# A change to a kernel

A Trainium2 kernel in raw Bass. Each change is traced through the code before it is run; then its result is given, and at the end why.

## The inputs

The reference program's inputs, by name, type and shape:

~~~text
L0_attn_x: float32 [16, 256, 128]
L0_attn_W: float32 [128, 384]
L0_ffn_router_w: float32 [8, 128]
L0_ffn_rg: float32 [8, 128, 512]
L0_ffn_ru: float32 [8, 128, 512]
L0_ffn_rd: float32 [8, 512, 128]
L0_ffn_sg: float32 [128, 1024]
L0_ffn_su: float32 [128, 1024]
L0_ffn_sd: float32 [1024, 128]
L1_attn_in_proj_weight: float32 [384, 128]
L1_attn_in_proj_bias: float32 [384]
L1_attn_out_proj_weight: float32 [128, 128]
L1_attn_out_proj_bias: float32 [128]
L1_ffn_w_red: float32 [128, 16]
L1_ffn_wg: float32 [8, 16]
L1_ffn_w1: float32 [8, 128, 512]
L1_ffn_b1: float32 [8, 512]
L1_ffn_w2: float32 [8, 512, 128]
L1_ffn_b2: float32 [8, 128]
~~~

## The kernel

This version passes the check below. Parts that the changes do not touch are left out, as marked.

~~~python
from contextlib import ExitStack
import numpy as np
import concourse.bass as bass
import concourse.mybir as mybir
F32 = mybir.dt.float32
BF16 = mybir.dt.bfloat16
I32 = mybir.dt.int32
U32 = mybir.dt.uint32
ALU = mybir.AluOpType
ACT = mybir.ActivationFunctionType
AX = mybir.AxisListType.X
P = 128
BATCH, SEQ, D = 16, 256, 128
T = BATCH * SEQ
NT = T // P
QT = SEQ // P
LN_EPS = 1e-5
# ... lines 18 to 24 left out
GT = 4
NG = NT // GT
BIG = 3e38
NH, HD = 16, 8
# ... lines 29 to 37 left out
FULL = 4
CLAMPED = 9
# ... lines 40 to 46 stand in the diff
NO_TOKEN = 1 << 20
W_ALL = 2 * I1 + I1 // P + D
EXP_LAG = 25
COMBINE_0, COMBINE_1, STATS, VARIANCE, NORM, TURN, HT, QKV, QK_COPY, VALUES = -41, -40, -39, -38, -33, -30, -29, -26, -25, -19
SPLIT_MAX_0, SPLIT_MAX_1, TURN_MAX, COPY_MAX = NH + 1, NH + 2, NH + 4, NH + 5
# ... lines 52 to 59 stand in the diff
        bits = int(np.array(rest, np.float32).view(np.uint32))
        bits = (bits + 0x7FFF + ((bits >> 16) & 1)) & 0xFFFF0000
        part = np.array(bits, np.uint32).view(np.float32)
        parts.append(float(part))
# ... lines 64 to 67 left out
STRIP = [sum(BIAS_PARTS[:h]) for h in range(FULL)] + [sum(BIAS_PARTS[FULL:h]) for h in range(FULL, CLAMPED)]
def bias_from(h, k):
    return 0 if h < FULL else (P * k + int(MAX_BIAS / SLOPES[h]) + 1) // 2 * 2
def batch_at(slot, offset):
    c, r = divmod(slot - offset, NH)
    return c if r == 0 and 0 <= c < BATCH else None
# ... lines 74 to 76 left out
def alive(b, n):
    return not isinstance(b, int) or 0 <= b < n
def pipelined(eng, step, n, lag, peel=2, places=2, ahead=0):
    for b in range(peel):
        step(b, b % places)
    with eng.Fori(peel // places, (n - ahead) // places) as i:
        for k in range(places):
            step(places * i + k, k)
    for b in range(n - ahead, n + lag):
        step(b, b % places)
# ... lines 87 to 90 left out
def _build(nc, t, ctx):
    def sb(name, shape, dt=F32):
        return ctx.enter_context(nc.sbuf_tensor(name, shape, dt))
# ... lines 94 to 100 stand in the diff
    var = sb("var", [P, NT])
    rstd = sb("rstd", [P, NT])
    ln_tmp = sb("ln_tmp", [P, 4, NT])
    token_no = sb("token_no", [P, NT])
    minus_half = sb("minus_half", [P, NT])
# ... lines 106 to 113 left out
    rt = [sb(f"rt{k}", [P, NT, E0])[:] for k in range(6)]
    rs = [sb(f"rs{k}", [P, NT])[:] for k in range(8)]
# ... lines 116 to 124 left out
    bo = sb("bo", [P, D])
    w_redT = sb("w_redT", [GD, D])
    wgT = sb("wgT", [GD, E1])
    wg_all = sb("wg_all", [P, E1, GD])
    w_gate = sb("w_gate", [P, E1])
    inv_norm = sb("inv_norm", [P, E1])
# ... lines 131 to 138 stand in the diff
    back_row = sb("back_row", [P, E0, CT, 1], U32)
# ... lines 140 to 146 stand in the diff
        n = int(np.prod(shape[1:])) * (2 if dt == BF16 else 4) // 4
        a = arena[:, used[0]:used[0] + n]
        used[0] += n
        assert used[0] <= ARENA, used
        if dt != F32:
            a = a.bitcast(dt)
        if len(shape) > 2:
            names = "abcde"[:len(shape) - 1]
            a = a.rearrange(f"p ({' '.join(names)}) -> p {' '.join(names)}",
                            **{n: m for n, m in zip(names[1:], shape[2:])})
        return a
# ... lines 158 to 211 left out
    oTu = carve([P, NH // HG, SEQ])
    rinv3 = carve([P, QT, NH])
# ... lines 214 to 219 stand in the diff
    rel = carve([P, SEQ + P])
# ... lines 221 to 224 left out
    one_row = carve([P, SEQ], BF16)
# ... lines 226 to 236 stand in the diff
    gj = carve([P, 2, I1 // P, P])
# ... lines 238 to 243 left out
    const_done = sem("const_done")
    stats_done = sem("stats_done")
    var_done = sem("var_done")
    rstd_done = sem("rstd_done")
# ... lines 248 to 306 left out
    h3_done = sem("h3_done")
# ... lines 308 to 311 left out
    qk3_done = sem("qk3_done")
# ... lines 313 to 325 left out
    max_rows_done = sem("max_rows_done")
# ... lines 327 to 335 left out
    o3_done = sem("o3_done")
# ... lines 337 to 344 stand in the diff
    prefill5 = sem("prefill5")
    sq_done = sem("sq_done")
    norm_root = sem("norm_root")
    gate_mm = sem("gate_mm")
    gate_done = sem("gate_done")
    h5_done = sem("h5_done")
    tr5 = sem("tr5")
    h5T_done = sem("h5T_done")
    router5_mm = sem("router5_mm")
    less_done = sem("less_done")
    exp5_done = sem("exp5_done")
# ... lines 356 to 363 stand in the diff
    trj = sem("trj")
# ... lines 365 to 370 left out
    stored = [sem(f"stored{k}") for k in range(2)]
    xg_dram = nc.dram_tensor("xg_rows", (SLOTS + 2 * T, ID_ROW), F32).ap()
    back_dram = nc.dram_tensor("back_rows", (2 * T, D), F32).ap()
    sorted_dram = nc.dram_tensor("sorted_rows", (TILES * P, ROW), F32).ap()
    out_rows = t["out"].rearrange("b s d -> (b s) d")
    part_dram = nc.dram_tensor("qk_parts", (2, 2, PARTS, P, SEQ), BF16).ap()
    def wait_apart(eng, *waits):
        for s, v in waits:
            eng.wait_ge(s, v)
            eng.sem_inc(waits_met, 1)
# ... lines 381 to 386 left out
    def _(sp):
# ... lines 388 to 398 left out
        for dst, src in ((w_redT[:], t["w_redT"]), (wgT[:], t["wgT"]), (wg_all[:], t["wg"].partition_broadcast(P))):
            sp.dma_start(dst, src).then_inc(gate_in, 16)
        sp.wait_ge(empty_set, 2)
        sp.dma_start(sorted_dram.rearrange("(p n) d -> p n d", p=P),
                     empty_row[:].unsqueeze(1).to_broadcast([P, TILES, ROW])).then_inc(prefill5, 16)
        sp.dma_start(xg_dram[0:SLOTS].rearrange("(p n) d -> p n d", p=P),
                     empty_row[:, 0:ID_ROW].unsqueeze(1).to_broadcast([P, SLOTS // P, ID_ROW])).then_inc(prefill, 16)
        sp.dma_start(back_dram.rearrange("(p n) d -> p n d", p=P),
                     empty_row[:, 0:D].unsqueeze(1).to_broadcast([P, 2 * T // P, D])).then_inc(prefill, 16)
# ... lines 408 to 428 left out
        def replicate(c):
            wait_apart(sp, (parts_done, c + 1), *([(qk3_in[(c - 2) % RING], 192 * ((c - 2) // RING + 1))] if c >= 2 else []))
            sp.dma_start(part_dram[c % 2].rearrange("w a p t -> p (w a) t"), part.rearrange("p w a t -> p (w a) t")).then_inc(parts_out[c % 2], 16)
            wait_apart(sp, (parts_out[c % 2], 16 * (c // 2 + 1)), *([(st3_mm, NH * (c - RING + 1))] if c >= RING else []))
# ... lines 433 to 443 left out
        def send_max(c):
            wait_apart(sp, (max_rows_done, c + 1))
            sp.dma_start(qs[MROW:KALL, c % RING], max_rows[0:PARTS * NH, c % 2]).then_inc(max_in[c % 2], 16)
# ... lines 447 to 451 left out
        for r in range(RING):
            for dst, first, src in ((qs, LIN, q_row), (qs, LIN + PARTS, slope_rows), (ks, LIN, slope_rows),
                                    (ks, LIN + PARTS, k_row), (ks, MROW, one_row)):
                sp.dma_start(dst[first:first + PARTS, r], src[0:PARTS * NH]).then_inc(rows_in, 16)
# ... lines 456 to 466 left out
        sp.wait_ge(st3_mm, NH * BATCH)
# ... lines 468 to 471 left out
        def sorted_rows(j, p):
# ... lines 473 to 483 stand in the diff
        nc.gpsimd.memset(keep[:], 1.0).then_inc(const_zero, 1)
        nc.gpsimd.memset(minus_half[:], -0.5).then_inc(const_zero, 1)
        pool.wait_ge(const_zero, 3)
        nc.gpsimd.affine_select(out=ident[:], in_=ident[:], compare_op=ALU.not_equal, fill=1.0, base=0,
                                pattern=[[-1, P]], channel_multiplier=1).then_inc(const_done, 1)
        nc.gpsimd.affine_select(out=keep[:], in_=keep[:], compare_op=ALU.is_ge, fill=0.0, base=0,
                                pattern=[[-P, QT], [1, SEQ]], channel_multiplier=-1).then_inc(const_done, 1)
        def rsqrt(n):
            pool.wait_ge(var_done, n + 1)
            nc.gpsimd.tensor_tensor(rstd[:], var[:], minus_half[:], ALU.pow).then_inc(rstd_done, 1)
# ... lines 494 to 502 left out
        nc.gpsimd.iota(spare_slot[:], pattern=[[2 * P, NT], [1, 2]], base=SLOTS, channel_multiplier=2,
                       allow_small_or_imprecise_dtypes=True).then_inc(const_done, 1)
# ... lines 505 to 507 left out
        nc.gpsimd.memset(half[:], 0.5)
        nc.gpsimd.iota(tile_no[:], pattern=[[1, TILES], [0, E1]], base=0, channel_multiplier=0,
# ... lines 510 to 515 stand in the diff
        nc.gpsimd.memset(slope_row[:], 0.0).then_inc(slope_set, 1)
        pool.wait_ge(slope_set, 1)
        for h in range(FULL, NH):
# ... lines 519 to 521 left out
        nc.gpsimd.tensor_copy(ident_b[:], ident[:]).then_inc(slope_set, 1)
        rsqrt(1)
        pool.wait_ge(ms_done, 1)
        nc.gpsimd.tensor_tensor(r_rms, r_rms, minus_half[:], ALU.pow).then_inc(rms_done, 1)
        def keep_rows(g, p):
# ... lines 527 to 532 stand in the diff
                    pool.wait_ge(sent[k], 32 * i)
                nc.gpsimd.tensor_copy(send_rows[:, k, :, 0:D], xf[:, bass.ds(4 * i + k, 1), :].to_broadcast([P, 2, D]))
# ... lines 535 to 537 left out
            for k in range(4):
                for j in range(2):
                    nc.gpsimd.indirect_dma_start(out=xg_dram, out_offset=bass.IndirectOffsetOnAxis(ap=send_slot[:, k, j:j + 1], axis=0),
                                                 in_=send_rows[:, k, j, :], in_offset=None).then_inc(sent[k], 16)
# ... lines 542 to 551 left out
        def bias_strips():
            pool.wait_ge(slope_in, 16)
            strip(nc.gpsimd.iota(rel, pattern=[[1, SEQ + P]], base=-P, channel_multiplier=-1, allow_small_or_imprecise_dtypes=True))
            for h in range(CLAMPED):
                rest, rest2, n = bias_r, bias_f, BIAS_PARTS[h]
                if h < FULL:
                    parts = [strip_a[:, STRIP[h] + a, :] for a in range(n)]
                    f, r, src = bias_f, bias_r, rel
                    strip(nc.gpsimd.tensor_scalar(f, src, SLOPES[h], MAX_BIAS, ALU.mult, ALU.min))
                else:
                    parts = [strip_b[:, STRIP[h] + a, :] for a in range(n)]
# ... lines 563 to 575 left out
            nc.gpsimd.tensor_scalar(slope_rows[0:n], one_row[0:n], slope_col[:, 0:1], None, ALU.mult).then_inc(rows_set, 1)
# ... lines 577 to 593 left out
        def root(c):
            pool.wait_ge(var3_done, c + 1)
            nc.gpsimd.tensor_tensor(rstd3[:, c % 2], mv[:, c % 2, :, 2], minus_half[:, 0:QT], ALU.pow).then_inc(rstd3_done, 1)
        def parts(c):
            wait_apart(pool, (qk3_done, c + 1), *([(parts_out[(c - 1) % 2], 16 * ((c - 1) // 2 + 1))] if c >= 1 else []))
            nc.gpsimd.tensor_copy(part[:, :, 0, :], qkf).then_inc(split, 1)
            wait_apart(pool, (split, 3 * c + 1))
            nc.gpsimd.tensor_tensor(qkf, qkf, part[:, :, 0, :], ALU.subtract).then_inc(split, 1)
            wait_apart(pool, (split, 3 * c + 2))
# ... lines 603 to 627 stand in the diff
                                         in_=rj[:, p, :], in_offset=None, bounds_check=T - 1,
# ... lines 629 to 638 stand in the diff
    def eo_count(e, p):
        return 8 * CT * (e - p)
    @block.vector
    def _(dve):
        def link(ins):
            chain[0] += 1
            ins.then_inc(dve_chain, 1)
            dve.wait_ge(dve_chain, chain[0])
        def norm_stats():
            m0, m1 = stats[:, :, 1], stats[:, :, 4]
            v0, v1 = stats[:, :, 2], stats[:, :, 5]
            link(nc.vector.tensor_tensor(ln_tmp[:, 0, :], m0, m1, ALU.add))
            nc.vector.tensor_scalar(mean[:], ln_tmp[:, 0, :], 0.5, None, ALU.mult)
            link(nc.vector.tensor_tensor(ln_tmp[:, 1, :], m0, m1, ALU.subtract))
            link(nc.vector.tensor_tensor(ln_tmp[:, 2, :], ln_tmp[:, 1, :], ln_tmp[:, 1, :], ALU.mult))
            nc.vector.tensor_tensor(ln_tmp[:, 3, :], v0, v1, ALU.add)
            link(nc.vector.tensor_scalar(ln_tmp[:, 2, :], ln_tmp[:, 2, :], D / 4.0, None, ALU.mult))
            link(nc.vector.tensor_tensor(ln_tmp[:, 3, :], ln_tmp[:, 2, :], ln_tmp[:, 3, :], ALU.add))
            nc.vector.tensor_scalar(var[:], ln_tmp[:, 3, :], 1.0 / D, LN_EPS, ALU.mult,
                                    ALU.add).then_inc(var_done, 1)
# ... lines 659 to 667 left out
        dve.wait_ge(rstd_done, 1)
        dve.wait_ge(const_done, 2)
# ... lines 670 to 713 left out
        dve.wait_ge(rstd_done, 2)
# ... lines 715 to 717 left out
        nc.vector.tensor_scalar(r_rms, ln_tmp[:, 0, :], RMS_EPS, None, ALU.add).then_inc(ms_done, 1)
# ... lines 719 to 743 left out
        def ranks(out, counted):
# ... lines 745 to 747 left out
            for e in range(E0):
                last = nc.vector.tensor_tensor_scan(upto[:, :, e], ones_t[:], totals[:, :, e], 0.0, ALU.mult, ALU.add)
# ... lines 750 to 755 stand in the diff
        logits, rest, rank = rt[0], rt[1], rt[2]
        link(nc.vector.tensor_tensor(logits, bank[6][:, 0:256].rearrange("p (t e) -> p t e", e=E0),
                                     r_rms.unsqueeze(2).to_broadcast([P, NT, E0]), ALU.mult))
        first_max(logits, 0, oh[:, 0], rs[0], rs[1])
        link(nc.vector.scalar_tensor_tensor(out=rest, in0=oh[:, 0], scalar=-BIG, in1=logits, op0=ALU.mult, op1=ALU.add))
# ... lines 761 to 766 stand in the diff
        weight = rk[0]
        nc.vector.tensor_copy(weight[:, :, 0], rs[7])
        link(nc.vector.tensor_tensor(weight[:, :, 1], rs[5], rs[7], ALU.mult))
# ... lines 770 to 780 left out
        link(nc.vector.tensor_tensor(goes, goes, spare_slot[:], ALU.subtract))
        link(nc.vector.tensor_tensor(goes, goes, fits, ALU.mult))
# ... lines 783 to 788 stand in the diff
                dve.wait_ge(down_mm, free)
            nc.vector.tensor_tensor(out, sil[:, k, 0:out.shape[1]], bank[4 + k][:, 0:out.shape[1]], ALU.mult).then_inc(hid_done, 1)
        def shared(g, p):
            for c in range(8):
# ... lines 793 to 795 left out
                if c == 4 and alive(d, NG):
                    dve.wait_ge(down_mm, d + 1)
                    xs = x[:, bass.ds(GT * d, GT), :]
                    nc.vector.tensor_tensor(xs, bank[6 + q][:].rearrange("p (j d) -> p j d", d=D), xs, ALU.add).then_inc(down_read, 1)
        pipelined(dve, shared, NG, 1, 4)
        def routed(s, p):
            e, q = s - 1, 1 - p
            for k in range(8):
                if alive(e, E0):
                    c, half = k // 2, k % 2
# ... lines 806 to 844 left out
        def norm3(c):
# ... lines 846 to 851 left out
            last.then_inc(h3_done, 1)
        def values(c):
            dve.wait_ge(v3_mm, c + 1)
            if c >= RING:
                dve.wait_ge(pv3_mm, NH // HG * (c - RING + 1))
# ... lines 857 to 870 left out
        def max_parts_0(c):
            wait_apart(dve, (max3_done, NH * (c + 1)), *([(max_tr, c)] if c >= 1 else []))
# ... lines 873 to 875 left out
            nc.vector.tensor_tensor(max_rest, nm, max_part[:, :, 0, :], ALU.subtract).then_inc(max_split, 1)
        def max_parts_1(c):
# ... lines 878 to 880 left out
            nc.vector.tensor_tensor(max_part[:, :, 2, :], max_rest, max_part[:, :, 1, :], ALU.subtract).then_inc(max_parts_done, 1)
        def divide(e, u):
            sums = bank[5][:].rearrange("p (n d) -> p n d", d=TILE)
            dve.wait_ge(ob_tr, QT * e + u + 1)
            nc.vector.reciprocal(rinv3[:, u], sums[:, :, HD]).then_inc(rinv3_done, 1)
            if u == 0 and e >= 1:
                dve.wait_ge(oT3_tr, e)
            dve.wait_ge(rinv3_done, QT * e + u + 1)
# ... lines 889 to 906 stand in the diff
                row_max(n)
            if (c := batch_at(slot3, SPLIT_MAX_0)) is not None:
# ... lines 909 to 921 left out
            if (c := batch_at(slot3, VALUES)) is not None:
                values(c)
            if (c := batch_at(slot3, DIVIDE_0)) is not None:
# ... lines 925 to 966 stand in the diff
        ranks(rank, count5_mm)
        counts, first, upto = tile_rs[:, 0], tile_rs[:, 1], tile_rs[:, 2]
        link(nc.vector.tensor_scalar(counts, rt[5][:, NT - 1, :], float(P - 1), None, ALU.add))
# ... lines 970 to 972 left out
        link(nc.vector.tensor_tensor_scan(upto, ones_t[:, 0:E1], counts, 0.0, ALU.mult, ALU.add))
        link(nc.vector.tensor_tensor(first, upto, counts, ALU.subtract))
        link(nc.vector.tensor_scalar(upto, first, float(P), None, ALU.mult))
# ... lines 976 to 992 stand in the diff
            if alive(j, TILES):
                if alive(j - 4, TILES):
                    dve.wait_ge(y_done, j - 3)
                e = dve.value_load(tile_expert[0:1, bass.ds(j, 1)], min_val=0, max_val=E1 - 1)
                nc.vector.tensor_copy(w_own[:, p % 4], w_all[:, bass.ds(e, 1), :].rearrange("p a w -> p (a w)")).then_inc(own_done, 1)
# ... lines 998 to 1005 stand in the diff
                nc.vector.tensor_tensor(yj[:, q2], bank[4 + q2][:, 0:D], w_own[:, q, 2 * I1 + I1 // P:W_ALL], ALU.add).then_inc(y_done, 1)
                if alive(c - 2, TILES):
                    dve.wait_ge(stored[q2], 8 * (c - q2))
                dve.wait_ge(y_done, c + 1)
# ... lines 1010 to 1016 stand in the diff
            c = b - 2
            if alive(c, BATCH):
# ... lines 1019 to 1022 left out
                for u in range(QT):
                    last = nc.scalar.activation(probs[:, p, u, :], scores[:, p, u, :], ACT.Exp, scale=-1.0,
                                                bias=negmax[:, p, u:u + 1], accum_out=rowsum[:, p, u:u + 1])
                last.then_inc(exp_done, 1)
            if alive(b, BATCH):
# ... lines 1028 to 1030 left out
                nc.scalar.activation(hT[:, p], psum_T(p), ACT.Copy).then_inc(hT_done, 1)
            if alive(c, BATCH):
# ... lines 1033 to 1035 left out
                nc.scalar.activation(probsT[:].rearrange("p u k -> p (u k)"), bank[5][:], ACT.Copy).then_inc(pT_done, 1)
            if alive(b, BATCH):
# ... lines 1038 to 1040 left out
                nc.scalar.activation(qk[:, p].rearrange("p a k -> p (a k)"), bank[1][:], ACT.Copy).then_inc(qk_done, 1)
# ... lines 1042 to 1044 left out
                nc.scalar.activation(v[:, p].rearrange("p u d -> p (u d)"), psum_V(p), ACT.Copy).then_inc(v_done, 1)
        pipelined(act, step, BATCH, 2, 4)
        def keep_xT(g, p):
            act.wait_ge(xft_done, g + 1)
            nc.scalar.activation(xfT[:, bass.ds(GT * P * g, GT * P)], xf_tile[:, p], ACT.Copy).then_inc(xfT_done, 1)
        pipelined(act, keep_xT, NG, 0)
        act.wait_ge(d12_done, 1)
        nc.scalar.activation(rs[5], rs[4], ACT.Exp).then_inc(e2_done, 1)
# ... lines 1053 to 1061 left out
        def routed(s, p):
            if alive(s, E0):
# ... lines 1064 to 1067 left out
                nc.scalar.activation(xgT[:, p, 512:CAP], bank[1][:, 0:P], ACT.Copy).then_inc(xgT_done, 1)
# ... lines 1069 to 1078 left out
        def keep_group(g):
# ... lines 1080 to 1083 left out
            nc.scalar.activation(oTu[:, k, :], bank[4][:, 0:SEQ], ACT.Copy).then_inc(po_copied, 1)
        def turned(c):
# ... lines 1086 to 1088 left out
            nc.scalar.activation(hT3, bank[6][:, 0:SEQ], ACT.Copy).then_inc(hT3_done, 1)
        def copy_qk(c):
# ... lines 1091 to 1094 left out
            nc.scalar.activation(qkf[:, 1], bank[7][:, SEQ:2 * SEQ], ACT.Identity, bias=bqk[:, 1:2]).then_inc(qk3_done, 1)
        def copy_max(c):
# ... lines 1097 to 1099 left out
            nc.scalar.activation(max_rows[0:PARTS * NH, c % 2], bank[7][0:PARTS * NH, 0:P].bitcast(BF16), ACT.Copy).then_inc(max_rows_done, 1)
        def copy_oT(e):
            act.wait_ge(oT3_tr, e + 1)
# ... lines 1103 to 1108 stand in the diff
                exponent(n)
            n = head_at(slot3, EXP_LAG + 4)
            if n is not None and n % HG == HG - 1:
# ... lines 1112 to 1114 left out
            if (c := batch_at(slot3, QK_COPY)) is not None:
                copy_qk(c)
            if (c := batch_at(slot3, COPY_MAX)) is not None:
# ... lines 1118 to 1123 stand in the diff
            if alive(j, TILES):
                act.wait_ge(trj, j + 1)
                if alive(j - 2, TILES):
                    act.wait_ge(up_mm, j - 1)
                nc.scalar.activation(hjT[:, p % 2], bank[p % 2][:, 0:P], ACT.Copy).then_inc(hjT_done, 1)
            c, q, q2 = j - 1, (p - 1) % 4, (p - 1) % 2
            if alive(c, TILES):
                act.wait_ge(up_mm, c + 1)
                if alive(c - 2, TILES):
                    act.wait_ge(down5_mm, c - 1)
                for f in range(I1 // P):
# ... lines 1135 to 1141 stand in the diff
        pe.wait_ge(w_in, 16)
        def step(b, p):
# ... lines 1144 to 1196 left out
        def route(g, p):
# ... lines 1198 to 1205 left out
            if alive(c, NG):
                pe.wait_ge(xft_done, c + 1)
                for j in range(GT):
                    last = nc.tensor.matmul(bank[6][:, bass.ds(E0 * (GT * c + j), E0)], xf_tile[:, q, P * j:P * j + P],
# ... lines 1210 to 1215 stand in the diff
                             start=True, stop=True).then_inc(counted, 1)
        pe.wait_ge(w_shared_in, 48)
# ... lines 1218 to 1222 left out
        def shared(g, p):
            for c in range(8):
                if alive(g, NG):
                    if c == 0:
                        pe.wait_ge(xfT_done, g + 1)
                    gate_up(8 * g + c, c % 2, 512, w_sg[:, P * c:P * c + P], w_su[:, P * c:P * c + P],
# ... lines 1229 to 1234 stand in the diff
                    pe.wait_ge(hid_done, 8 * (d + 1))
# ... lines 1236 to 1245 left out
        def routed(s, p):
# ... lines 1247 to 1254 left out
            for k in range(8):
                if alive(e, E0):
                    c, half = k // 2, k % 2
# ... lines 1258 to 1274 left out
        def turn(c):
            pe.wait_ge(h3_done, c + 1)
# ... lines 1277 to 1281 left out
        def project(c):
            pe.wait_ge(hT3_done, c + 1)
            if c >= 1:
                pe.wait_ge(qk3_done, c)
                pe.wait_ge(v3_done, c)
            if c >= 3:
                pe.wait_ge(max_rows_done, c - 2)
# ... lines 1289 to 1305 left out
        def turn_max(c):
            pe.wait_ge(max_parts_done, c + 1)
# ... lines 1308 to 1313 stand in the diff
            last.then_inc(max_tr, 1)
        def score_turned(n):
            c, h = divmod(n, NH)
# ... lines 1317 to 1344 left out
            last.then_inc(pv3_mm, 1)
# ... lines 1346 to 1352 stand in the diff
                last = nc.tensor.transpose(bank[5][:, P * g:P * g + P], oTu[:, g, P * u:P * u + P], ident[:])
# ... lines 1354 to 1359 left out
        def project_out(e):
            pe.wait_ge(oT3_done, e + 1)
# ... lines 1362 to 1367 stand in the diff
                score(n)
            n = head_at(slot3, EXP_LAG)
            if n is not None:
# ... lines 1371 to 1382 left out
            if (c := batch_at(slot3, TURN_1)) is not None:
                turn_back(c, 1)
            if (c := batch_at(slot3, TURN_OUT)) is not None:
# ... lines 1386 to 1412 stand in the diff
            if alive(j, TILES):
                pe.wait_ge(hj_done, j + 1)
                if alive(j - 2, TILES):
                    pe.wait_ge(hjT_done, j - 1)
                nc.tensor.transpose(bank[p % 2][:, 0:P], hj[:, p % 2], ident[:]).then_inc(trj, 1)
# ... lines 1418 to 1428 left out
            if alive(c, TILES):
                pe.wait_ge(gelu_done, c + 1)
                if alive(c - 2, TILES):
                    pe.wait_ge(y_done, c - 1)
                for f in range(I1 // P):
# ... lines 1434 to 1440 stand in the diff
def layout(inputs):
# ... lines 1442 to 1471 left out
~~~

## The check

Each version is built for the chip and then run in the instruction-level simulator with its race detector on. The run must end, and the outputs must be finite and agree with the reference within bounds. A version can fail by a data race, a semaphore race, a deadlock, NaN or inf, wrong values, a read of memory that it has not written, or a refusal by the build. The simulator fills memory that was never written with NaN and refuses most reads of bytes that still belong to an earlier tile.

## Change 1, to the kernel above

~~~diff
--- before.py
+++ after.py
@@ -40,7 +40,7 @@
 RING = 4
 QK_SCALE = float(HD) ** -0.5
 E1, I1, GD = 8, 512, 16
-TILES = NT + E1
+TILES = NT + E1 - 1
 ROW = D + 4
 XR = 8
 ID_ROW = D + 1
@@ -52,8 +52,10 @@
 BACK = NH - 1 + EXP_LAG + 5
 TURN_0, DIVIDE_0, TURN_1, DIVIDE_1 = BACK, BACK + 1, BACK + 3, BACK + 6
 TURN_OUT, COPY_OUT, OUT = BACK + 8, BACK + 9, BACK + 11
-RESIDUAL_0, RESIDUAL_1, RESIDUAL_STATS = BACK + 14, BACK + 15, BACK + 19
-FIRST_SLOT, LAST_SLOT = COMBINE_0, NH * (BATCH - 1) + RESIDUAL_STATS + 1
+RESIDUAL, RESIDUAL_STATS, RESIDUAL_VARIANCE = BACK + 14, BACK + 15, BACK + 19
+NORM_5, TURN_5, COPY_5, ROUTER_5, LOGITS_5 = BACK + 22, BACK + 27, BACK + 28, BACK + 30, BACK + 31
+ROOT_LAG = 5
+FIRST_SLOT, LAST_SLOT = COMBINE_0, NH * (BATCH - 1) + LOGITS_5 + 1
 def bf16_parts(value):
     parts, rest = [], np.float32(value)
     for _ in range(PARTS):
@@ -94,7 +96,8 @@
     def sem(name):
         return ctx.enter_context(nc.semaphore(name))
     bank = [ctx.enter_context(nc.psum_tensor(f"bank{n}", [P, 512], F32)) for n in range(8)]
-    x = sb("x", [P, NT, D])
+    xw = sb("xw", [P, NT, ROW])
+    x = xw[:, :, 0:D]
     ident = sb("ident", [P, P])
     stats = sb("stats", [P, NT, 6])
     mean = sb("mean", [P, NT])
@@ -131,8 +134,8 @@
     half = sb("half", [P, E1])
     tile_no = sb("tile_no", [P, TILES, E1])
     empty_row = sb("empty_row", [P, ROW])
-    send5_slot = sb("send5_slot", [P, 4, 1], U32)
-    slot5 = sb("slot5", [P, NT], U32)
+    slot5 = sb("slot5", [P, NT, 1], U32)
+    lg5 = sb("lg5", [P, NT, E1])
     n_int = sb("n_int", [P, E1], I32)
     tile_expert = sb("tile_expert", [P, TILES], I32)
     token = sb("token", [P, 2, 1], U32)
@@ -140,7 +143,7 @@
     ident_b = sb("ident_b", [P, P], BF16)
     slope_row = sb("slope_row", [1, PARTS * NH])
     slope_col = sb("slope_col", [PARTS * NH, 1])
-    ARENA = 37190
+    ARENA = 37040
     arena = sb("arena", [P, ARENA])
     used = [0]
     def carve(shape, dt=F32):
@@ -214,6 +217,10 @@
     o3 = carve([P, QT, D])
     oT3 = carve([P, SEQ])
     prT3 = carve([P, 2 * HG, QT, SEQ])
+    bn5 = carve([P, 2, QT, 6])
+    mv5 = carve([P, 2, QT, 2])
+    h5 = carve([P, 2, QT, D])
+    h5T = carve([P, SEQ])
     used[0] = max(used[0], after_routed)
     strip_a = carve([P, sum(BIAS_PARTS[:FULL]), SEQ + P], BF16)
     strip_b = carve([P, sum(BIAS_PARTS[FULL:]), SEQ], BF16)
@@ -226,11 +233,7 @@
     slope_rows = carve([P, SEQ], BF16)
     used[0] = 0
     w_all = carve([P, E1, W_ALL])
-    h5 = carve([P, 2, GT, D])
-    h5T = carve([P, 2, GT * P])
     w_own = carve([P, 4, W_ALL])
-    extra = carve([P, NT, 4])
-    send5 = carve([P, 4, ROW])
     xr = carve([P, XR, ROW])
     hj = carve([P, 2, D])
     hjT = carve([P, 2, P])
@@ -337,8 +340,13 @@
     oT3_tr = sem("oT3_tr")
     oT3_done = sem("oT3_done")
     out3_mm = sem("out3_mm")
-    res3_a = sem("res3_a")
+    bo_done = sem("bo_done")
     res3_done = sem("res3_done")
+    st5_done = sem("st5_done")
+    var5_done = sem("var5_done")
+    root5_step = sem("root5_step")
+    rstd5_done = sem("rstd5_done")
+    lg5_done = sem("lg5_done")
     gate_in = sem("gate_in")
     w_all_in = sem("w_all_in")
     empty_set = sem("empty_set")
@@ -356,8 +364,7 @@
     picked5 = sem("picked5")
     count5_mm = sem("count5_mm")
     slots5_done = sem("slots5_done")
-    staged5 = sem("staged5")
-    sent5 = [sem(f"sent5{k}") for k in range(4)]
+    sent5 = sem("sent5")
     xr_in = [sem(f"xr_in{k}") for k in range(XR)]
     hj_done = sem("hj_done")
     own_done = sem("own_done")
@@ -473,11 +480,10 @@
             if alive(j - XR, TILES):
                 sp.wait_ge(rj_done, j - XR + 1)
             sp.dma_start(xr[:, p], sorted_dram[bass.ds(P * j, P)]).then_inc(xr_in[p], 16)
-        for k in range(4):
-            sp.wait_ge(sent5[k], 16 * NT // 4)
-        pipelined(sp, sorted_rows, TILES, 0, XR, XR)
+        sp.wait_ge(sent5, 16 * NT)
+        pipelined(sp, sorted_rows, TILES, 0, XR, XR, XR - 1)
         for k in range(2):
-            sp.wait_ge(stored[k], 16 * TILES // 2)
+            sp.wait_ge(stored[k], 16 * ((TILES + 1 - k) // 2))
     @block.gpsimd
     def _(pool):
         nc.gpsimd.memset(ident[:], 0.0).then_inc(const_zero, 1)
@@ -510,6 +516,8 @@
                        allow_small_or_imprecise_dtypes=True)
         nc.gpsimd.iota(token_no[:], pattern=[[P, NT]], base=0, channel_multiplier=1,
                        allow_small_or_imprecise_dtypes=True).then_inc(const_done, 1)
+        pool.wait_ge(const_done, 4)
+        nc.gpsimd.tensor_copy(xw[:, :, D], token_no[:])
         rsqrt(0)
         nc.gpsimd.iota(alibi[:, 0, :], pattern=[[-1, SEQ + P]], base=P, channel_multiplier=1,
                        allow_small_or_imprecise_dtypes=True).then_inc(alibi_done, 1)
@@ -527,6 +535,8 @@
             wait_apart(pool, (h4_done, g + 1))
             nc.gpsimd.tensor_copy(xf[:, bass.ds(GT * g, GT), :], h4[:, p]).then_inc(xf_done, 1)
         pipelined(pool, keep_rows, NG, 0)
+        pool.wait_ge(sq_done, 1)
+        nc.gpsimd.tensor_tensor(inv_norm[:], inv_norm[:], half[:], ALU.pow).then_inc(norm_root, 1)
         def send(i):
             for k in range(4):
                 if not isinstance(i, int):
@@ -603,25 +613,32 @@
             nc.gpsimd.tensor_copy(part[:, :, 1, :], qkf).then_inc(split, 1)
             wait_apart(pool, (split, 3 * c + 3))
             nc.gpsimd.tensor_tensor(part[:, :, 2, :], qkf, part[:, :, 1, :], ALU.subtract).then_inc(parts_done, 1)
+        def output_bias(c):
+            pool.wait_ge(h3_done, c + 1)
+            xs = x[:, QT * c:QT * c + QT, :]
+            nc.gpsimd.tensor_tensor(xs, xs, bo[:].unsqueeze(1).to_broadcast([P, QT, D]), ALU.add).then_inc(bo_done, 1)
+        def root5(e):
+            shift, scale = xw[:, QT * e:QT * e + QT, D + 2], xw[:, QT * e:QT * e + QT, D + 3]
+            pool.wait_ge(var5_done, e + 1)
+            nc.gpsimd.tensor_scalar(scale, mv5[:, e % 2, :, 1], LN_EPS, None, ALU.add).then_inc(root5_step, 1)
+            nc.gpsimd.tensor_scalar(shift, mv5[:, e % 2, :, 0], -1.0, None, ALU.mult).then_inc(root5_step, 1)
+            pool.wait_ge(root5_step, 3 * e + 2)
+            nc.gpsimd.tensor_tensor(scale, scale, minus_half[:, 0:QT], ALU.pow).then_inc(root5_step, 1)
+            pool.wait_ge(root5_step, 3 * e + 3)
+            nc.gpsimd.tensor_tensor(shift, shift, scale, ALU.mult).then_inc(rstd5_done, 1)
         root(0)
-        for c in range(BATCH):
-            parts(c)
+        for c in range(BATCH + ROOT_LAG):
+            if alive(c, BATCH):
+                parts(c)
             if alive(c + 1, BATCH):
                 root(c + 1)
-        rsqrt(2)
-        pool.wait_ge(sq_done, 1)
-        nc.gpsimd.tensor_tensor(inv_norm[:], inv_norm[:], half[:], ALU.pow).then_inc(norm_root, 1)
+            if alive(c, BATCH):
+                output_bias(c)
+            if alive(c - ROOT_LAG, BATCH):
+                root5(c - ROOT_LAG)
         def send_sorted(i):
-            for k in range(4):
-                if not isinstance(i, int):
-                    pool.wait_ge(sent5[k], 16 * i)
-                nc.gpsimd.tensor_copy(send5[:, k, 0:D], x[:, 4 * i + k, :])
-                nc.gpsimd.tensor_copy(send5[:, k, D:ROW], extra[:, 4 * i + k, :])
-                nc.gpsimd.tensor_copy(send5_slot[:, k, :], slot5[:, bass.ds(4 * i + k, 1)]).then_inc(staged5, 1)
-            wait_apart(pool, (staged5, 4 * i + 4))
-            for k in range(4):
-                nc.gpsimd.indirect_dma_start(out=sorted_dram, out_offset=bass.IndirectOffsetOnAxis(ap=send5_slot[:, k, :], axis=0),
-                                             in_=send5[:, k, :], in_offset=None).then_inc(sent5[k], 16)
+            nc.gpsimd.indirect_dma_start(out=sorted_dram, out_offset=bass.IndirectOffsetOnAxis(ap=slot5[:, i, :], axis=0),
+                                         in_=xw[:, i, :], in_offset=None).then_inc(sent5, 16)
         def store(j, p):
             wait_apart(pool, (rj_done, j + 1))
             nc.gpsimd.indirect_dma_start(out=out_rows, out_offset=bass.IndirectOffsetOnAxis(ap=token[:, p, :], axis=0),
@@ -629,10 +646,9 @@
                                          oob_is_err=False).then_inc(stored[p], 16)
         pool.wait_ge(slots5_done, 1)
         pool.wait_ge(prefill5, 16)
-        send_sorted(0)
-        with pool.Fori(1, NT // 4) as i:
+        for i in range(NT):
             send_sorted(i)
-        pipelined(pool, store, TILES, 0)
+        pipelined(pool, store, TILES, 0, 2, 2, 1)
     chain = [0]
     def hidden_e(p):
         return hidden[:, p].rearrange("p c t -> p (c t)")[:, 0:I0 // P * CAP].rearrange("p (c t) -> p c t", t=CAP)
@@ -750,6 +766,9 @@
             link(last)
             link(nc.vector.tensor_tensor(out, upto, totals, ALU.subtract))
             link(nc.vector.tensor_tensor(out, out, bank[7][:, 0:256].rearrange("p (t e) -> p t e", e=E0), ALU.add))
+        dve.wait_ge(gate_in, 48)
+        link(nc.vector.tensor_tensor(wg_all[:], wg_all[:], wg_all[:], ALU.mult))
+        nc.vector.tensor_reduce(inv_norm[:], wg_all[:], AX, ALU.add).then_inc(sq_done, 1)
         dve.wait_ge(router_mm, NG)
         dve.wait_ge(rms_done, 1)
         dve.wait_ge(const_done, 3)
@@ -761,6 +780,8 @@
         first_max(rest, 1, oh[:, 1], rs[2], rs[3])
         nc.vector.tensor_tensor(rs[4], rs[3], rs[1], ALU.subtract).then_inc(d12_done, 1)
         nc.vector.tensor_tensor(picked_b, oh[:, 0], oh[:, 1], ALU.add).then_inc(picked, 1)
+        dve.wait_ge(gate_mm, 1)
+        nc.vector.tensor_copy(w_gate[:], bank[7][:, 0:E1]).then_inc(gate_done, 1)
         dve.wait_ge(e2_done, 1)
         link(nc.vector.tensor_scalar(rs[6], rs[5], 1.0, None, ALU.add))
         link(nc.vector.reciprocal(rs[7], rs[6]))
@@ -783,6 +804,10 @@
         link(nc.vector.tensor_tensor(goes, goes, spare_slot[:], ALU.add))
         nc.vector.tensor_tensor(gate_w[:], weight, fits, ALU.mult)
         nc.vector.tensor_copy(slot[:], goes).then_inc(slots_done, 1)
+        dve.wait_ge(norm_root, 1)
+        link(nc.vector.tensor_scalar(inv_norm[:], inv_norm[:], 1e-4, None, ALU.max))
+        link(nc.vector.reciprocal(inv_norm[:], inv_norm[:]))
+        nc.vector.tensor_tensor(w_gate[:], w_gate[:], inv_norm[:], ALU.mult).then_inc(gate_done, 1)
         def product(n, k, out, free):
             dve.wait_ge(sil_done, n + 1)
             if free is not None:
@@ -889,18 +914,20 @@
             nc.vector.tensor_tensor(o3[:, u].rearrange("p (h d) -> p h d", d=HD), sums[:, :, 0:HD],
                                     rinv3[:, u].unsqueeze(2).to_broadcast([P, NH, HD]), ALU.mult).then_inc(o3_done, 1)
         def residual(e):
+            dve.wait_ge(bo_done, e + 1)
             dve.wait_ge(out3_mm, e + 1)
             xs = x[:, QT * e:QT * e + QT, :]
-            nc.vector.tensor_tensor(xs, bank[5][:, 0:SEQ].rearrange("p (u d) -> p u d", d=D), xs, ALU.add).then_inc(res3_a, 1)
-        def residual_bias(e):
-            dve.wait_ge(res3_a, 2 * e + 1)
-            xs = x[:, QT * e:QT * e + QT, :]
-            nc.vector.tensor_tensor(xs, xs, bo[:].unsqueeze(1).to_broadcast([P, QT, D]), ALU.add).then_inc(res3_a, 1)
+            nc.vector.tensor_tensor(xs, bank[5][:, 0:SEQ].rearrange("p (u d) -> p u d", d=D), xs, ALU.add).then_inc(res3_done, 1)
         def residual_stats(e):
-            wait_apart(dve, (res3_a, 2 * e + 2))
-            for u in range(QT):
-                last = nc.vector.bn_stats(stats[:, 2 * e + u, :], x[:, 2 * e + u, :])
-            last.then_inc(res3_done, 1)
+            wait_apart(dve, (res3_done, e + 1))
+            for u in range(QT):
+                last = nc.vector.bn_stats(bn5[:, e % 2, u, :], x[:, QT * e + u, :])
+            last.then_inc(st5_done, 1)
+        def residual_variance(e):
+            wait_apart(dve, (st5_done, e + 1), *([(rstd5_done, e - 1)] if e >= 2 else []))
+            for u in range(QT):
+                last = nc.vector.bn_aggr(mv5[:, e % 2, u, :], bn5[:, e % 2, u, :])
+            last.then_inc(var5_done, 1)
         for slot3 in range(FIRST_SLOT, LAST_SLOT):
             n = head_at(slot3, 1)
             if n is not None:
@@ -925,42 +952,14 @@
                 divide(c, 0)
             if (c := batch_at(slot3, DIVIDE_1)) is not None:
                 divide(c, 1)
-            if (c := batch_at(slot3, RESIDUAL_0)) is not None:
+            if (c := batch_at(slot3, RESIDUAL)) is not None:
                 residual(c)
-            if (c := batch_at(slot3, RESIDUAL_1)) is not None:
-                residual_bias(c)
             if (c := batch_at(slot3, RESIDUAL_STATS)) is not None:
                 residual_stats(c)
-        dve.wait_ge(res3_done, BATCH)
-        norm_stats()
-        dve.wait_ge(gate_in, 48)
-        link(nc.vector.tensor_tensor(wg_all[:], wg_all[:], wg_all[:], ALU.mult))
-        nc.vector.tensor_reduce(inv_norm[:], wg_all[:], AX, ALU.add).then_inc(sq_done, 1)
-        dve.wait_ge(gate_mm, 1)
-        nc.vector.tensor_copy(w_gate[:], bank[7][:, 0:E1]).then_inc(gate_done, 1)
-        dve.wait_ge(norm_root, 1)
-        link(nc.vector.tensor_scalar(inv_norm[:], inv_norm[:], 1e-4, None, ALU.max))
-        link(nc.vector.reciprocal(inv_norm[:], inv_norm[:]))
-        dve.wait_ge(rstd_done, 3)
-        def norm5(g, p):
-            if alive(g, NG):
-                if alive(g - 2, NG):
-                    dve.wait_ge(tr5, g - 1)
-                for j in range(GT):
-                    last = nc.vector.tensor_scalar(h5[:, p, j, :], x[:, GT * g + j, :], mean[:, bass.ds(GT * g + j, 1)],
-                                                   rstd[:, bass.ds(GT * g + j, 1)], ALU.subtract, ALU.mult)
-                last.then_inc(h5_done, 1)
-            c, q = g - 1, 1 - p
-            if alive(c, NG):
-                dve.wait_ge(tr5, c + 1)
-                if alive(c - 2, NG):
-                    dve.wait_ge(router5_mm, c - 1)
-                nc.vector.tensor_copy(h5T[:, q, :], bank[q][:]).then_inc(h5T_done, 1)
-        pipelined(dve, norm5, NG, 1, 4)
-        dve.wait_ge(router5_mm, NG)
-        logits, less, rank = rt[0], rt[1], rt[2]
-        link(nc.vector.tensor_tensor(logits, bank[6][:, 0:256].rearrange("p (t e) -> p t e", e=E1),
-                                     inv_norm[:].unsqueeze(1).to_broadcast([P, NT, E1]), ALU.mult))
+            if (c := batch_at(slot3, RESIDUAL_VARIANCE)) is not None:
+                residual_variance(c)
+        dve.wait_ge(lg5_done, BATCH)
+        logits, less, rank = lg5[:], rt[1], rt[2]
         first_max(logits, 0, oh[:, 0], rs[0], rs[1])
         nc.vector.tensor_copy(picked_b, oh[:, 0]).then_inc(picked5, 1)
         nc.vector.tensor_tensor(less, logits, rs[1].unsqueeze(2).to_broadcast([P, NT, E1]), ALU.subtract).then_inc(less_done, 1)
@@ -976,17 +975,14 @@
         link(nc.vector.tensor_tensor(rank, rank, upto.unsqueeze(1).to_broadcast([P, NT, E1]), ALU.add))
         link(nc.vector.tensor_tensor(rank, rank, oh[:, 0], ALU.mult))
         link(nc.vector.tensor_reduce(rs[2], rank, AX, ALU.add))
-        nc.vector.tensor_copy(slot5[:], rs[2])
+        nc.vector.tensor_copy(slot5[:, :, 0], rs[2])
         tiles = tile_no[:]
         link(nc.vector.tensor_tensor(tiles, tiles, first.unsqueeze(1).to_broadcast([P, TILES, E1]), ALU.is_ge))
         link(nc.vector.tensor_reduce(owner, tiles, AX, ALU.add))
         nc.vector.tensor_scalar(tile_expert[:], owner, -1.0, None, ALU.add)
         dve.wait_ge(exp5_done, 1)
         link(nc.vector.tensor_reduce(rs[3], less, AX, ALU.add))
-        nc.vector.reciprocal(extra[:, :, 1], rs[3])
-        nc.vector.tensor_copy(extra[:, :, 0], token_no[:])
-        nc.vector.tensor_copy(extra[:, :, 2], mean[:])
-        nc.vector.tensor_copy(extra[:, :, 3], rstd[:]).then_inc(slots5_done, 1)
+        nc.vector.reciprocal(xw[:, :, D + 1], rs[3]).then_inc(slots5_done, 1)
         dve.wait_ge(w_all_in, 64)
         dve.wait_ge(slots5_done, 1)
         def tile_step(j, p):
@@ -998,8 +994,8 @@
                 dve.wait_ge(xr_in[p], 16 // XR * (j - p) + 16)
                 if alive(j - 2, TILES):
                     dve.wait_ge(trj, j - 1)
-                nc.vector.tensor_scalar(hj[:, p % 2], xr[:, p, 0:D], xr[:, p, D + 2:D + 3], xr[:, p, D + 3:D + 4],
-                                        ALU.subtract, ALU.mult).then_inc(hj_done, 1)
+                nc.vector.tensor_scalar(hj[:, p % 2], xr[:, p, 0:D], xr[:, p, D + 3:D + 4], xr[:, p, D + 2:D + 3],
+                                        ALU.mult, ALU.add).then_inc(hj_done, 1)
             c, q, q2, r = j - 3, (p + 1) % 4, (p + 1) % 2, (p - 3) % XR
             if alive(c, TILES):
                 dve.wait_ge(down5_mm, c + 1)
@@ -1010,7 +1006,7 @@
                 nc.vector.tensor_copy(token[:, q2], xr[:, r, D:D + 1])
                 nc.vector.scalar_tensor_tensor(out=rj[:, q2], in0=yj[:, q2], scalar=xr[:, r, D + 1:D + 2],
                                                in1=xr[:, r, 0:D], op0=ALU.mult, op1=ALU.add).then_inc(rj_done, 1)
-        pipelined(dve, tile_step, TILES, 3, XR, XR)
+        pipelined(dve, tile_step, TILES, 3, XR, XR, XR - 1)
     @block.scalar
     def _(act):
         def step(b, p):
@@ -1103,6 +1099,23 @@
             if e >= 1:
                 act.wait_ge(out3_mm, e)
             nc.scalar.activation(oT3, bank[5][:, 0:SEQ], ACT.Copy).then_inc(oT3_done, 1)
+        def norm5(e):
+            act.wait_ge(rstd5_done, e + 1)
+            if e >= 2:
+                act.wait_ge(tr5, e - 1)
+            for u in range(QT):
+                i = QT * e + u
+                last = nc.scalar.activation(h5[:, e % 2, u, :], x[:, i, :], ACT.Identity, scale=xw[:, i, D + 3:D + 4],
+                                            bias=xw[:, i, D + 2:D + 3])
+            last.then_inc(h5_done, 1)
+        def turned5(e):
+            act.wait_ge(tr5, e + 1)
+            if e >= 1:
+                act.wait_ge(router5_mm, e)
+            nc.scalar.activation(h5T, bank[7][:, 0:SEQ], ACT.Copy).then_inc(h5T_done, 1)
+        def keep_logits(e):
+            act.wait_ge(router5_mm, e + 1)
+            nc.scalar.activation(lg5[:, QT * e:QT * e + QT, :].rearrange("p t e -> p (t e)"), bank[7][:, SEQ:SEQ + QT * E1], ACT.Copy).then_inc(lg5_done, 1)
         for slot3 in range(FIRST_SLOT, LAST_SLOT):
             n = head_at(slot3, EXP_LAG + 1)
             if n is not None:
@@ -1118,6 +1131,12 @@
                 copy_max(c)
             if (c := batch_at(slot3, COPY_OUT)) is not None:
                 copy_oT(c)
+            if (c := batch_at(slot3, NORM_5)) is not None:
+                norm5(c)
+            if (c := batch_at(slot3, COPY_5)) is not None:
+                turned5(c)
+            if (c := batch_at(slot3, LOGITS_5)) is not None:
+                keep_logits(c)
         act.wait_ge(less_done, 1)
         nc.scalar.activation(rt[1], rt[1], ACT.Exp).then_inc(exp5_done, 1)
         def tile_step(j, p):
@@ -1135,7 +1154,7 @@
                     last = nc.scalar.activation(gj[:, q2, f, :], bank[2 + q2][:, P * f:P * f + P], ACT.Gelu,
                                                 bias=w_own[:, q, 2 * I1 + f:2 * I1 + f + 1])
                 last.then_inc(gelu_done, 1)
-        pipelined(act, tile_step, TILES, 1, 4, 4)
+        pipelined(act, tile_step, TILES, 1, 4, 4, 3)
     @block.tensor
     def _(pe):
         pe.wait_ge(const_done, 2)
@@ -1210,6 +1229,8 @@
                                             w_router, start=True, stop=True)
                 last.then_inc(router_mm, 1)
         pipelined(pe, route, NG, 1, 4)
+        pe.wait_ge(gate_in, 48)
+        nc.tensor.matmul(bank[7][:, 0:E1], w_redT[:], wgT[:], start=True, stop=True).then_inc(gate_mm, 1)
         def count(counted):
             nc.tensor.matmul(bank[7][:, 0:256], upper[:], picked_b.rearrange("p t e -> p (t e)"), start=True, stop=True)
             nc.tensor.matmul(bank[7][:, 256:512], ones_b[:], picked_b.rearrange("p t e -> p (t e)"),
@@ -1229,6 +1250,7 @@
                             xfT[:, bass.ds(512 * g, 512)])
                 if isinstance(g, int) and g == 0 and c == 1:
                     pe.wait_ge(picked, 1)
+                    pe.wait_ge(gate_done, 1)
                     count(count_mm)
                 d, q = g - 1, 1 - p
                 if c == 1 and alive(d, NG):
@@ -1308,6 +1330,8 @@
             if c >= 1:
                 pe.wait_ge(max_rows_done, c)
             pe.wait_ge(qk3_done, min(c + 3, BATCH))
+            if c >= 4:
+                pe.wait_ge(lg5_done, c - 3)
             for u in range(QT):
                 last = nc.tensor.transpose(bank[7][0:PARTS * NH, P // 2 * u:P // 2 * u + P // 2].bitcast(BF16),
                                            max_part[:, u].rearrange("p a h -> p (a h)"), ident_b[:])
@@ -1346,7 +1370,7 @@
         def turn_back(e, u):
             pe.wait_ge(po_copied, NH // HG * (e + 1))
             if u == 0 and e >= 1:
-                pe.wait_ge(res3_a, 2 * e - 1)
+                pe.wait_ge(res3_done, e)
             if u > 0:
                 pe.wait_ge(o3_done, QT * e + u)
             for g in range(NH // HG):
@@ -1362,6 +1386,22 @@
             for u in range(QT):
                 last = nc.tensor.matmul(bank[5][:, D * u:D * u + D], oT3[:, P * u:P * u + P], w_out[:], start=True, stop=True)
             last.then_inc(out3_mm, 1)
+        def turn5(e):
+            pe.wait_ge(h5_done, e + 1)
+            pe.wait_ge(qk3_done, min(e + 7, BATCH))
+            pe.wait_ge(max_rows_done, min(e + 4, BATCH))
+            if e >= 1:
+                pe.wait_ge(lg5_done, e)
+            for u in range(QT):
+                last = nc.tensor.transpose(bank[7][:, P * u:P * u + P], h5[:, e % 2, u, :], ident[:])
+            last.then_inc(tr5, 1)
+        def route5(e):
+            if e == 0:
+                pe.wait_ge(gate_done, 2)
+            pe.wait_ge(h5T_done, e + 1)
+            for u in range(QT):
+                last = nc.tensor.matmul(bank[7][:, SEQ + E1 * u:SEQ + E1 * u + E1], h5T[:, P * u:P * u + P], w_gate[:], start=True, stop=True)
+            last.then_inc(router5_mm, 1)
         for slot3 in range(FIRST_SLOT, LAST_SLOT):
             n = head_at(slot3, 0)
             if n is not None:
@@ -1386,27 +1426,10 @@
                 turn_out(c)
             if (c := batch_at(slot3, OUT)) is not None:
                 project_out(c)
-        pe.wait_ge(res3_done, BATCH)
-        pe.wait_ge(gate_in, 48)
-        nc.tensor.matmul(bank[7][:, 0:E1], w_redT[:], wgT[:], start=True, stop=True).then_inc(gate_mm, 1)
-        def route5(g, p):
-            if alive(g, NG):
-                pe.wait_ge(h5_done, g + 1)
-                if alive(g - 2, NG):
-                    pe.wait_ge(h5T_done, g - 1)
-                for j in range(GT):
-                    last = nc.tensor.transpose(bank[p][:, P * j:P * j + P], h5[:, p, j, :], ident[:])
-                last.then_inc(tr5, 1)
-            c, q = g - 1, 1 - p
-            if alive(c, NG):
-                if isinstance(c, int) and c == 0:
-                    pe.wait_ge(gate_done, 1)
-                pe.wait_ge(h5T_done, c + 1)
-                for j in range(GT):
-                    last = nc.tensor.matmul(bank[6][:, bass.ds(E1 * (GT * c + j), E1)], h5T[:, q, P * j:P * j + P],
-                                            w_gate[:], start=True, stop=True)
-                last.then_inc(router5_mm, 1)
-        pipelined(pe, route5, NG, 1, 4)
+            if (c := batch_at(slot3, TURN_5)) is not None:
+                turn5(c)
+            if (c := batch_at(slot3, ROUTER_5)) is not None:
+                route5(c)
         pe.wait_ge(picked5, 1)
         count(count5_mm)
         def tile_step(j, p):
@@ -1434,7 +1457,7 @@
                     last = nc.tensor.matmul(bank[4 + q2][:, 0:D], gj[:, q2, f, :], w_own[:, q, I1 + D * f:I1 + D * f + D],
                                             start=(f == 0), stop=(f == I1 // P - 1))
                 last.then_inc(down5_mm, 1)
-        pipelined(pe, tile_step, TILES, 2, 4, 4)
+        pipelined(pe, tile_step, TILES, 2, 4, 4, 3)
 _INS = ["L0_attn_x", "L0_attn_W", "L0_ffn_router_w", "L0_ffn_rg", "L0_ffn_ru", "L0_ffn_rd", "L0_ffn_sg", "L0_ffn_su",
         "L0_ffn_sd", "L1_attn_in_proj_weight", "L1_attn_in_proj_bias", "L1_attn_out_proj_weight",
         "L1_attn_out_proj_bias", "L1_ffn_w_red", "L1_ffn_wg", "L1_ffn_w1", "L1_ffn_b1", "L1_ffn_w2", "L1_ffn_b2"]
~~~

### Trace

1. The hunks in order.
- `TILES` goes from 40 to 39; slot offsets, `ROOT_LAG`, `LAST_SLOT` change.
- `x` becomes columns 0:128 of `xw [P, NT, 132]`.
- `slot5` becomes `[P, NT, 1]`, `lg5` is new, `send5_slot` goes; ARENA 37190 to 37040.
- Carves: `bn5`, `mv5`, `h5`, `h5T` follow `prT3`; the old `h5`, `h5T`, `extra`, `send5` go.
- Semaphores: `bo_done`, `st5_done`, `var5_done`, `root5_step`, `rstd5_done`, `lg5_done`, single `sent5`; `res3_a`, `staged5` go.
- SP: waits on `sent5`, `stored`, with `ahead` values.
- Pool: token column, early `pow`, `output_bias`, `root5`, direct scatter from `xw`.
- DVE: gate weights moved early, `residual`, `residual_variance`, new tail.
- ACT: `norm5`, `turned5`, `keep_logits`, all on bank 7.
- PE: early gate matmul, `turn5`, `route5` on bank 7, changed bank 5 wait.

2. Is 39 tiles enough? The worst sum of eight ceilings is floor((4096 + 8*127)/128) = floor(39.94) = 39. It is enough.
Loops: SP with peel 8, ahead 7 runs 0..7, then Fori(1, 4) gives 8..31, then 32..38. DVE ends at 41 with lag 3. ACT and PE with ahead 3 run 0..3, 4..35, then 36 to 39 or 40. Pool runs 0, 1, 2..37, 38. Places agree with b modulo the count.
Final `stored` waits are 16*20 and 16*19, matching even and odd tiles. The middle wait `8 * (c - q2)` counts earlier stores of one parity. Closed.

3. Are all 132 columns of `xw` written before the scatter? D is written by `tensor_copy(xw[:, :, D], token_no[:])`, D+1 by DVE `reciprocal`, D+2 and D+3 by `root5`, 0:D through `x`.
The printed `const_done` increments are two selects, `spare_slot`, then `token_no`, so waiting for 4 covers `token_no`; lines 505-507 are left out and could hold another.
The copy has no increment of its own, but `rsqrt(0)` follows it. Each Q7 core takes Pool instructions in order, so completion of that later instruction on every core implies the copy ended. `rstd_done` leads through DVE to `slots5_done`, which Pool awaits. `root5` results reach `slots5_done` through `rstd5_done`, ACT, PE, `lg5_done`. Closed.

4. Does the scatter count hold? 32 DMAs raise `sent5` by 16 each; SP waits for 512, the whole total, so no partial count is trusted, which fits the Trainium skill's DMA page on shared semaphores. `slot5[:, i, :]` is `[P, 1]`, source `[P, 132]`, destination row 132. `xw` is not rewritten afterwards, so no staging wait is missing. `prefill5` is awaited first.

5. Early gate work. DVE squares `wg_all` after `gate_in` 48 and raises `sq_done`; Pool takes it after `keep_rows`, and DVE awaits `norm_root` only after `slots_done`. Pool's `keep_rows` needs `h4_done`, produced earlier on DVE. No cycle.
PE writes bank 7 columns 0:8 after `route`, whose last trip waits for all of `xft_done`; DVE copies to `w_gate`; `count` waits `gate_done` 1 before rewriting bank 7. The earlier bank 7 use in the first stage is left out, but data from it already feeds `x`, hence `xft_done`.
`w_gate` times `inv_norm` scales columns by expert, and `inv_norm` is equal on every partition, so the logits keep their former values. The second write of `w_gate` follows several linked DVE instructions, so its first write is complete. `route5(0)` waits `gate_done` 2. Closed.

6. In-place bias on `x`. Pool `output_bias(c)` waits `h3_done` c+1, after `norm3(c)` has read `x`; `residual` waits `bo_done` e+1. Who orders the load of `bo`? The wait is in a left-out line; Pool has met `qk3_done` and `h3_done` by then, which carry ACT, PE and DVE preamble waits. Nothing printed breaks it.

7. Can Pool lag enough to deadlock? BACK = 15+25+5 = 45. `root5(e)` follows `parts(e+5)` (QK copy at slot 16e+55) and `root(e+6)` (variance at 16e+58); `var5_done` comes at 16e+64 and ACT needs the result at 16e+67. `parts(e+5)` also needs `parts_out` of batch e+4, whose rows PE needs by slot 16e+64 anyway. The next `parts(e+6)` starts from a copy at 16e+71 and feeds scores from 16e+96. All producers have earlier slots. For e = 15, c = 20 runs only `root5(15)`. Closed.

8. Pool chain in `root5`. Two increments, wait 3e+2, pow, wait 3e+3, multiply. At e=0: 2 then 3; at e=7: 23 then 24; at e=15: 47 then 48. Each wait needs every earlier increment, all from Pool. `mv5[e % 2]` is rewritten only after `rstd5_done` e-1, meaning `root5(e-2)` ended. `bn5` is written again by the same DVE after `residual_variance(e-2)`, with `var5`'s consumer already awaited in `residual_variance(e-1)` or by the `res3_done` e+1 wait in `residual_stats(e)`. `shift` is -mean*rstd and `hj` is x*D+3 plus D+2, so the values agree.

9. Bank 7 sharing, modulo 16 slots: `turn_max` 4, `copy_max` 5, `project` 6, QK copy 7, `turn5` 8, copy 9, `route5` 11, logits 12.
Does `turn5(e)` at 16e+72 meet an unread result? The latest `project` is e+6 at 16e+70, and it waits `qk3_done` e+7; the latest `turn_max` is e+3 at 16e+68, and it waits `max_rows_done` e+4; then `lg5_done` e. All close.
Does the next writer meet ACT? `turn_max(c)` at 16c+20 follows logits c-4 at 16c+12 and waits `lg5_done` c-3. `project(c)` at 16c-26 follows `turn_max(c-3)` at 16c-28, so it inherits that wait: for c=7, `turn_max(4)` awaits logits 0. At e=15 no `project` or `turn_max` remains.
`route5` writes 256:272 only after `h5T_done`, the end of ACT's read of the same bank, so the PSUM collision rule in the Trainium skill's PSUM page is met. `keep_logits` waits `router5_mm`. Last, `count(count5_mm)` follows `picked5`, after `lg5_done` 16. Closed.

10. `h5[e % 2]` waits `tr5` e-1, so `turn5(e-2)` ended. `h5T` waits `router5_mm` e. ACT scale and bias are `[P, 1]` slices of `xw`, legal pointer operands by the Trainium skill's ScalarE page.

11. Bank 5: `turn_back(e, 0)` waits `res3_done` e, the read by `residual(e-1)` at 16e+43 before slot 16e+45. This equals the old 2e-1 count of `res3_a`.

12. Arena reuse. `w_all` takes words 0..9248 and is loaded after `st3_mm` 256, while `h5` lives until slot 316. `prT3` is also live after the last score and is carved just before `bn5`, so the new buffers lie beyond it. `w_own` and `xr` are written after `slots5_done`, which follows every attention reader. New carves add 24+8+512+256 = 800 words against a smaller ARENA; the left-out carves prevent a total. Outside the arena growth is under 1 KiB net, and no total can be formed.

13. Nothing printed fails. The riskiest new access is PE's bank 7 use in `turn5` and `route5` beside `project` and `turn_max`; `pe.wait_ge(lg5_done, c - 3)` with the waits at the head of `turn5` closes it. Remaining doubt lies in the left-out space sum, lines 505-507 and the `bo` wait. The forecast is a pass.

Verdict before the run: it passes the check (chance of passing: 80 in 100).

### Result

The version passed the check. It also gave the right result on a Trainium2 chip.

## Why change 1 passed

A near version failed with a data race:

~~~text
RaceCondition: Single-core race (core 0)
WRITE(arena) without proper synchronization with prior op READ(arena) which is DVE instruction #1996, but this WRITE is only synchronized with DVE instructions through #1994. The current op is SDMA packets on HWDGE queue of SP (qSPDynamicHW) engines 0,1,2,3,4,5,6,7,8,9,10,11,12,13,14,15 (#324 on engine 0).
[cut]
~~~

From that version to this one:

~~~diff
--- before.py
+++ after.py
@@ -482,5 +482,5 @@
             sp.dma_start(xr[:, p], sorted_dram[bass.ds(P * j, P)]).then_inc(xr_in[p], 16)
         sp.wait_ge(sent5, 16 * NT)
-        pipelined(sp, sorted_rows, TILES, 0, XR, XR - 1)
+        pipelined(sp, sorted_rows, TILES, 0, XR, XR, XR - 1)
         for k in range(2):
             sp.wait_ge(stored[k], 16 * ((TILES + 1 - k) // 2))
~~~

The ring `xr` has eight slots. DVE takes tile j from slot j modulo 8, so SP must load with the same modulus and wait for the tile that last used the slot.

`pipelined(sp, sorted_rows, TILES, 0, XR, XR, XR - 1)` gives peel 8, places 8, ahead 7: trips 0..7, `Fori(1, 4)` for 8..31, then 32..38. A load j from 8 on waits `rj_done` j-7, met when tile j-8's last read has finished. DVE runs 0..7, 8..31, 32..41 with the same slots.

The near version passed `XR - 1` as `places`, leaving ahead at 0. Its peeled trip 7 then writes slot 7 % 7 = 0. `alive(-1, TILES)` is false, so no `rj_done` wait is issued, while DVE may still read tile 0 there. `Fori(1, 5)` then repeats tile 7 with a wait for 0. The message fits: an SP-queue DMA writes `arena` after a DVE read, ordered only through an earlier DVE instruction. That #1996 is a tile 0 read of `xr` is likely, since the pair is not named further. That the near version's missing tiles 35..38 would also break it is not run.

The deciding rule comes from the code: loader and reader must agree on slot and on the wait protecting it. The message confirms the race.

The trace in hindsight. Step 2 decided it: the trips and "Places agree with b modulo the count" both recount correctly.

Step 1: "all on bank 7" is false for `norm5`, which reads `x` and writes `h5`; only `turned5` and `keep_logits` read bank 7.

Step 8: "`var5`'s consumer already awaited in `residual_variance(e-1)`" is false. That call waits `rstd5_done` e-2, which ends `root5(e-3)`. The reuse of `bn5` rests on the `res3_done` e+1 wait in `residual_stats(e)`: DVE raises it in `residual(e)`, issued after the read in `residual_variance(e-2)`.

Step 12: "Outside the arena growth is under 1 KiB net" is false. Printed changes add 128 + 256 - 4 - 8 - 1 = 371 words, 1484 bytes; only after the arena's 600-byte cut is it 884. "`h5` lives until slot 316" is also false: its last read is `turn5(15)` at slot 312, and `h5T` is last read by `route5(15)` at 315; slot 316 is the last `keep_logits`.

Steps 3, 5, 6 and 12 lean on left-out lines. The pass settles that the build finds space and that the check meets no fault in the `bo` and `const_done` orders; the chip run shows right values.

To carry over. When a ring loop gains a remainder or its loop arguments change, bind each positional argument by name, then list the slot and wait of the last peeled trip, the first loop trip and the tail on both the loader and the reader.
